# A change to a kernel

A Trainium2 kernel in raw Bass. Each change is traced through the code before it is run; then its result is given, and at the end why.

## The inputs

From the reference program:

~~~python
kernel_name = 'mk_seq_preln_d2_jaxref_r8_4a1d2a'
~~~

The reference program's inputs, by name, type and shape:

~~~text
L0_attn_hidden_states: float32 [2, 1024, 128]
L0_attn_Wq: float32 [128, 128]
L0_attn_bq: float32 [128]
L0_attn_Wk: float32 [128, 128]
L0_attn_bk: float32 [128]
L0_attn_Wv: float32 [128, 128]
L0_attn_bv: float32 [128]
L0_attn_rel_bias: float32 [32, 16]
L0_ffn_W_r: float32 [128, 128]
L0_ffn_W_k: float32 [128, 128]
L0_ffn_W_v: float32 [128, 128]
L0_ffn_mu_r: float32 [128]
L0_ffn_mu_k: float32 [128]
L1_attn_lmlg: float32 [128]
L1_attn_theta: float32 [128]
L1_attn_last_conv_init: float32 [128]
L1_attn_ln_w: float32 [128]
L1_attn_ln_b: float32 [128]
L1_attn_w1: float32 [128, 512]
L1_attn_b1: float32 [512]
L1_attn_w2: float32 [512, 128]
L1_attn_b2: float32 [128]
L1_ffn_gate_w: float32 [8, 128]
L1_ffn_w1: float32 [8, 352, 128]
L1_ffn_w3: float32 [8, 352, 128]
L1_ffn_w2: float32 [8, 128, 352]
~~~

## The kernel

This version passes the check below. Parts that the changes do not touch are left out, as marked.

~~~python
import concourse.bass as bass
from concourse import mybir
from concourse.alu_op_type import AluOpType as ALU
from contextlib import ExitStack
import numpy as np
F32 = mybir.dt.float32
F32R = mybir.dt.float32r
BF16 = mybir.dt.bfloat16
U32 = mybir.dt.uint32
ACT = mybir.ActivationFunctionType
AX = mybir.AxisListType
B, S, D = 2, 1024, 128
H = 16
DH = D // H
NB = 32
NBLK = S // 128
PAIRS = B * H // 2
BAND = 32
EPS = 1e-5
DIAG, EDGE, STEP, BASED = 0, 256, 416, 544
# ... lines 21 to 23 left out
ROW_STEP = 48
ROW_MAX = 51
# ... lines 26 to 31 stand in the diff
                  * np.float32(16)).astype(np.int32)
    return np.where(n < 16, n, np.minimum(large, NB - 1))
def bias_selectors():
    sel = np.zeros((NB, WCOLS), np.float32)
    for at, distances, base in ((DIAG, range(-127, 128), 0), (EDGE, range(1, 160), NB - 1), (STEP, [BAND] * 128, 0),
                                (BASED, range(-127, 128), NB - 1)):
# ... lines 38 to 41 left out
def step_rows():
    rows = np.zeros((14, 2 * S), np.float32)
# ... lines 44 to 48 left out
    rows[13, 160:176] = np.tile(np.arange(NBLK), 2)
    rows[13, 176:192] = np.tile(np.arange(NBLK), 2) + np.repeat(np.arange(2) - 64, NBLK)
    return rows
class Pair:
    def __init__(self, turn, r):
        self.turn, self.r = turn, r
        self.set = r % 3
        self.use = r // 3 + turn
# ... lines 57 to 61 left out
class Chain:
    def __init__(self, eng, sem, base=0):
        self.eng, self.sem, self.base, self.k = eng, sem, base, 0
    def mark(self, ins):
        self.k += 1
        return ins.then_inc(self.sem, 1)
    def settle(self):
        self.eng.wait_ge(self.sem, self.base + self.k)
AHEAD = 6
MAX_AT = 12
RING = 2 * 16 + 1
KB_BUFS = 4
# ... lines 74 to 79 stand in the diff
    if slot == 2 * MAX_AT:
        return None
    return divmod(slot - (1 if slot > 2 * MAX_AT else 0), 2)
def context_rows_out(sp, p, CT, CD, ctx_out):
    for a in range(2):
        for half in range(2):
            g = 32 * (2 * a + half)
            sp.dma_start(CD[bass.ds(p.n, 1), a, :, half * 512:half * 512 + 512].rearrange("o c t -> (o c) t"),
                         CT[g:g + VW, p.set, :]).then_inc(ctx_out[p.set], 16)
def context_in(sp, b, XT, XN, CD, ctx_in):
    at = b * (H * VW * S)
# ... lines 91 to 97 stand in the diff
    QD, KD = dram("q_parts", (B * D, 3, S), BF16), dram("k_parts", (B * D, 3, S), BF16)
    WD, WPD = dram("bias_vectors", (2 * H, WCOLS - EDGE)), dram("bias_parts", (2 * H, 3, NPARTS), BF16)
    SD = dram("step_rows", (2 * H, 5, S), BF16)
    MD = dram("row_maxima", (PAIRS, 2, 2, S), BF16)
    def sb(name, shape, dt=F32):
        return ctx.enter_context(nc.sbuf_tensor("sb_" + name, shape, dt))
    def pb(name, shape):
        return ctx.enter_context(nc.psum_tensor(name, shape, F32))
    def sem(name):
        return ctx.enter_context(nc.semaphore(name))
# ... lines 108 to 111 left out
    KRB = sb("key_rows_b", [5, 2 * S], BF16)
    DELTA = sb("far_bias", [128, 2 * H])
# ... lines 114 to 120 stand in the diff
    QO, KO = sb("q_operand", [128, 3, S], BF16), sb("k_operand", [128, 3, 2 * S], BF16)
    TT, TP = sb("bias_tables", [128, 3, 2, 160]), sb("bias_table_parts", [96, 3, 2, 192], BF16)
    VB = sb("v_operand", [128, 3, 2, NBLK, 32])
    P = sb("probs", [128, KB_BUFS, 2, S])
    KR, WR = P[0:5, 3, :, :].rearrange("r c t -> r (c t)"), P[0:2 * H, 2, 0, 0:BASED]
# ... lines 126 to 128 left out
    MR = sb("max_rows", [32, 128], BF16)
    PA = [pb(f"psA{n}", [128, 512]) for n in range(3)]
    PB = pb("psB", [128, 4 * 512])
    PV = pb("psV", [128, 512])
    names = ("w_in bias_in flip_in rows_in half_ready x_ve x_rstd xn_ready xt_psum xt_ready q_psum k_psum v_psum "
             "q_full k_full q_high k_high q_rest0 k_rest0 q_mid0 k_mid0 q_low0 k_low0 q_rest1 k_rest1 q_mid1 k_mid1 "
# ... lines 135 to 146 stand in the diff
    K_BANKS = (quarter(1), PA[0][:], quarter(1), quarter(0))
    V_BANKS = (quarter(2), PA[1][:], quarter(2), quarter(1))
    x_v = x.rearrange("b (n p) d -> p (b n) d", p=128)
    def load_keys(eng, p, heads=range(2)):
        for a in heads:
            at = p.n * (16 * 3 * S) + a * DH * 3 * S
# ... lines 153 to 158 left out
        do_pair(Pair(0, 0), first=True)
# ... lines 160 to 255 left out
        def do_pair(p, first=False, left=2):
# ... lines 257 to 279 left out
    def _(pool):
# ... lines 281 to 300 left out
        for c in (2, 3):
            for full, parts, high, rest, mid, low, out in ((QF, QP, "q_high", "q_rest1", "q_mid1", "q_low1", q_out),
# ... lines 303 to 306 left out
                pool.tensor_tensor(full, full, hi, ALU.subtract).then_inc(s[rest], 1)
                pool.wait_ge(s[rest], c - 1)
                pool.tensor_copy(mi, full).then_inc(s[mid], 1)
                pool.wait_ge(s[mid], c - 1)
                pool.tensor_tensor(lo, full, mi, ALU.subtract).then_inc(s[low], 1)
        pool.wait_ge(s["flip_in"], 32)
        pool.wait_ge(s["xn_ready"], 16)
        pool.tensor_tensor(X[:], X[:], BV[:].rearrange("p (o d) -> p o d", o=1).to_broadcast([128, 16, D]), ALU.add
                           ).then_inc(bv_added, 1)
# ... lines 316 to 326 stand in the diff
        for n in range(2):
            act.dma_start(REL[:, H * n:H * n + H], rel).then_inc(s["bias_in"], 16)
        act.dma_start(KR, rows_d[0:5, :]).then_inc(s["rows_in"], 16)
        act.wait_ge(s["rows_in"], 16)
        nc.scalar.copy(KRB[:], KR).then_inc(s["key_rows"], 1)
        act.wait_ge(s["w_psum"], 1)
        nc.scalar.copy(W[:, 0:512], PA[0][0:2 * H, :])
        nc.scalar.copy(W[:, 512:WCOLS], PA[1][0:2 * H, 0:WCOLS - 512]).then_inc(s["w_copied"], 1)
        nc.scalar.copy(DELTA[:], PA[2][:, 0:2 * H]).then_inc(s["far_ready"], 1)
        act.wait_ge(s["w_in"], 16 * 6)
        nc.scalar.activation(BQS[:], BQ[:], ACT.Identity, scale=DH ** -0.5).then_inc(s["bq_scaled"], 1)
# ... lines 338 to 369 left out
        def do_pair(p, first=False, left=2):
            for j in range(2 * NBLK):
                kb, a = j // 2, j % 2
                act.wait_ge(s["b_ready"], p.n * 16 + (j + 1))
# ... lines 374 to 381 left out
                ins.then_inc(s["exp_done"], 1)
                if j == 2 and not first:
# ... lines 384 to 390 stand in the diff
        pe.wait_ge(s["bias_in"], 16 * 3)
        for at, out in ((0, PA[0]), (512, PA[1])):
# ... lines 393 to 405 left out
        def project(c, what="qkv"):
# ... lines 407 to 421 left out
                nc.tensor.matmul(K_BANKS[c], WK[:], xt, start=True, stop=True).then_inc(s["k_psum"], 1)
# ... lines 423 to 437 left out
        def scores(turn, j, p, t, half, fresh=False):
# ... lines 439 to 471 left out
        def values(p, kb, piece):
            pe.wait_ge(s["exp_done"], p.n * 16 + (2 * kb + 2))
            at = 256 * piece
# ... lines 475 to 487 left out
        def max_transpose(turn, p, last=False):
            if not last:
                free_bank(turn, 2 * MAX_AT)
# ... lines 491 to 496 stand in the diff
        pe.wait_ge(s["flip_ready"], 4)
        pe.wait_ge(s["key_copies"], 32)
        pe.wait_ge(s["k_high"], 2)
        pe.wait_ge(s["v_read"], 2)
        for t in range(16 + AHEAD):
            turn, j = (Pair(0, -2), t + 16 - AHEAD) if t < AHEAD else (Pair(0, -1), t - AHEAD)
# ... lines 503 to 513 left out
        def do_pair(p, first=False, left=2):
            for j in range(2 * NBLK):
# ... lines 516 to 525 left out
                if not first:
                    for kb, piece in VALUES_AFTER.get(j, ()):
# ... lines 528 to 533 stand in the diff
                values(Pair(0, 15), kb, piece)
    @block.vector
    def _(dve):
        own = Chain(dve, s["own_v"])
# ... lines 538 to 602 left out
        def pair_max(p):
            dve.wait_ge(s["a_used"], p.n * 32 + 32)
            nc.vector.tensor_reduce(M[:], MX[:, p.set, :, :, :], AX.X, ALU.max).then_inc(s["m_step"], 1)
# ... lines 606 to 610 left out
            dve.wait_ge(s["m_step"], p.n * 2 + 2)
            nc.vector.scalar_tensor_tensor(MHL[:, 1, :, :], M[:], -1.0, MHL[:, 0, :, :],
                                           ALU.mult, ALU.subtract).then_inc(s["max_parts"], 1)
# ... lines 614 to 618 left out
        def do_pair(p, first=False, left=2):
            for j in range(2 * NBLK):
                q, t = next_tile(p, j, left)
                if q:
                    tile_max(q, t)
# ... lines 624 to 636 stand in the diff
      "turn3": 46, "xmt": 47, "logits": 48, "top": 49, "gap": 50, "gates": 51}
LAST = START[-1] + AT["gates"] + 3
TILES = 2 * SLOT_TILES
# ... lines 640 to 644 left out
def tail_weights(nc, ctx, w):
    def sb(name, shape, dt=F32):
        return ctx.enter_context(nc.sbuf_tensor("wt_" + name, shape, dt))
    t = {"r": sb("r", [D, D]), "k": sb("k", [D, D]), "v": sb("v", [D, D]),
         "mu": sb("mu", [D, 2]), "rows": sb("rows", [128, 6, D]), "ln": sb("ln", [D, 2]), "l1": sb("l1", [D, FF]),
         "b1": sb("b1", [128, 4]), "l2": sb("l2", [128, 4, D]), "gate": sb("gate", [D, NE]),
         "iota": sb("iota", [128, NE]), "tri": sb("tri", [128, 128]), "numbers": sb("numbers", [128, 192]), "lane": sb("lane", [128, 1]),
         "w1": sb("w1", [D, NE, HID]), "w3": sb("w3", [D, NE, HID]), "w2": sb("w2", [128, NE, 3, D])}
    loads = [(t["r"][:], w["W_r"]), (t["k"][:], w["W_k"]), (t["v"][:], w["W_v"]),
# ... lines 654 to 664 left out
    for n, name in enumerate(("lmlg", "theta", "init", "ln_w", "ln_b", "b2")):
        loads.append((t["rows"][:, n, :], w[name].partition_broadcast(128)))
# ... lines 667 to 678 stand in the diff
        return [ctx.enter_context(nc.semaphore(f"t_{name}{k}")) for k in range(n)]
    pos_ready, xm_out = sems("pos_ready", 2), sems("xm_out", CH)
    x_in, y_out = sems("x_in", RING_X), sems("y_out", RING_Y)
    y_in, stored = sems("y_in", 4), sems("stored", 2)
    ve_ready, rstd_ready, nb_ready = (sems(n, CH) for n in ("ve", "rstd", "nb"))
    XMD = [nc.dram_tensor(f"rows_x{h}", (S, D), F32, kind="Internal").ap() for h in range(2)]
# ... lines 685 to 693 stand in the diff
    XM = XN_ALL
    RS, ST = per_chunk("rs", [128, 64]), per_chunk("st", [128, 4, 6])
# ... lines 696 to 705 stand in the diff
    RW, EW = sb("rw", [128, 16]), sb("ew", [128, 16])
    E1, E2 = sb("e1", [128, 16, NE]), sb("e2", [128, 16, NE])
    E12 = sb("e12", [128, 2, HALF + 1, NE], BF16)
    TL, CUM, BASE, OH = (sb(n, [128, 2, NE]) for n in ("tl", "cum", "base", "one8"))
# ... lines 710 to 720 left out
    BANK = [ctx.enter_context(nc.psum_tensor(f"bank{n}", [128, 512], F32)) for n in range(8)]
    R0, R1 = BANK[0::2], BANK[1::2]
    U_PS, V_PS, HX_PS, Y_PS = BANK[0:4]
    RANK, WHO_PS = (R1[1], R1[3]), (R0[1], R0[3])
# ... lines 725 to 730 stand in the diff
        return tile[:].rearrange("p g d -> p (g d)")
# ... lines 732 to 738 stand in the diff
        n = slot - TILES_FROM - 2
# ... lines 740 to 743 left out
    def _(sp):
        context_rows_out(sp, Pair(0, 15), CT, CD, ctx_out)
        for n in range(3):
            sp.wait_ge(ctx_out[n], 64 + 64 * (6 - (n > 0)))
        context_in(sp, 1, XT, XN_ALL, CD, ctx_in)
        def rows_out(c):
            sp.wait_ge(s["xm"], c + 1)
# ... lines 751 to 760 left out
        def half_out(h):
            for n in range(4):
                i = HALF * h + 2 * n
                sp.wait_ge(s["weights"], CH + i // 2 + 1)
                sp.dma_start(out_v[:, i:i + 2, :], X[:, i:i + 2, :]).then_inc(stored[h], 16)
# ... lines 766 to 773 left out
    def _(pool):
        own = Chain(pool, s["own_p"])
        own.mark(pool.memset(MHALF[:], -0.5))
        own.mark(pool.memset(ONES[:], 1.0))
# ... lines 778 to 788 stand in the diff
        def gather(n):
# ... lines 790 to 798 left out
        def scatter(n):
            h, k = divmod(n, SLOT_TILES)
            pool.wait_ge(s["ys"], n + 1)
            pool.indirect_dma_start(YD[h], bass.IndirectOffsetOnAxis(PLACE[h][:, k:k + 1], 0), YS[:, n % RING_Y, :], None,
                                    bounds_check=2 * S - 1, oob_is_err=False).then_inc(y_out[n % RING_Y], 16)
        for slot in range(SLOTS):
            for c, k in chunks_at(slot):
                if k == AT["rstd1"]:
                    rstd(c, 0)
# ... lines 808 to 814 stand in the diff
                if k == AT["rstd4"]:
# ... lines 816 to 825 left out
                    gather(n + GATHERED)
# ... lines 827 to 838 stand in the diff
                                           bias=NB[c][:, w, g:g + 1])
            return ins
        def step(c, k):
            if k == AT["norm1"]:
# ... lines 843 to 866 stand in the diff
                nc.scalar.copy(flat(H2T[c]), R1[c][:]).then_inc(s["h2t"], 1)
# ... lines 868 to 881 stand in the diff
                nc.scalar.copy(flat(XMT[c]), R1[c][:]).then_inc(s["xmt"], 1)
            if k == AT["gap"]:
                act.wait_ge(s["gap"], c + 1)
                nc.scalar.activation(EX[c][:], DL[c][:], ACT.Tanh, scale=0.5).then_inc(s["gap_tanh"], 1)
# ... lines 886 to 891 left out
        def tile_turned(n):
            at = slice(0 if n >= 1 else 384, 512 if n + 2 < TILES else 384)
            if n <= TILES:
                act.wait_ge(s["hx_psum"], n + 3)
                nc.scalar.copy(HX[:, n % 3, at], HX_PS[:, at]).then_inc(s["hx"], 1)
        for slot in range(SLOTS):
# ... lines 898 to 901 left out
            for n in tile_at_slot(slot):
# ... lines 903 to 913 stand in the diff
            return ins
# ... lines 915 to 922 stand in the diff
                for g in GROUPS:
# ... lines 924 to 934 stand in the diff
                for g in GROUPS:
                    to, at = R1[c][:, 128 * g:128 * g + 128], slice(128 * g, 128 * g + 128)
                    nc.tensor.matmul(to, now[:, at], R1W[:], start=True, stop=False)
# ... lines 938 to 944 stand in the diff
            if k == AT["turn2"]:
                pe.wait_ge(s["xn4"], c + 1)
                transpose4(XN[c], R1[c]).then_inc(s["t4"], 1)
            if AT["up"] <= k < AT["up"] + 4:
# ... lines 949 to 955 stand in the diff
                                 ).then_inc(s["up_hid"], 1)
            if k == AT["down"]:
                pe.wait_ge(s["hid"], 4 * c + 4)
                for g in GROUPS:
                    to = R0[c][:, 128 * g:128 * g + 128]
# ... lines 961 to 964 left out
                ins.then_inc(s["l2_psum"], 1)
            if k == AT["turn3"]:
                pe.wait_ge(s["xm"], c + 1)
                transpose4(XM[:, 4 * c:4 * c + 4, :], R1[c]).then_inc(s["t5"], 1)
# ... lines 969 to 971 left out
                    ins = nc.tensor.matmul(R0[c][:, 8 * g:8 * g + 8], XMT[c][:, g, :], t["gate"][:], start=True, stop=True)
                ins.then_inc(s["logits"], 1)
        def ranks(h):
# ... lines 975 to 977 left out
            e, to = E12[:, h], RANK[h][:, 0:NE * (HALF + 1)]
# ... lines 979 to 1028 left out
        for slot in range(SLOTS):
# ... lines 1030 to 1038 left out
                tile_down(n)
    @block.vector
# ... lines 1041 to 1076 stand in the diff
                own.mark(V.bn_stats(ST[c][:, g, :], src[:, g, :]))
            own.settle()
            for g in GROUPS:
                own.mark(V.bn_aggr(MV[c][:, g, :], ST[c][:, g, :]))
            own.settle()
            ins = V.tensor_scalar(VE[c][:, 0, :], MV[c][:, :, 1], EPS, None, ALU.add)
            if second:
                own.mark(ins)
                ins = V.tensor_scalar(VE[c][:, 1, :], MV[c][:, :, 1], 1.0 + EPS, EPS * EPS, ALU.mult, ALU.add)
                own.settle()
            ins.then_inc(ve_ready[c], 1)
# ... lines 1088 to 1102 stand in the diff
                                         R0[c][:].rearrange("p (g h w) -> p g h w", g=4, w=DH),
                                         RS[c][:].rearrange("p (g h o) -> p g h o", g=4, o=1).to_broadcast([128, 4, H, DH]),
# ... lines 1105 to 1108 left out
            if k == AT["stats1"]:
                stats(c, X1[c])
# ... lines 1111 to 1118 stand in the diff
                own.settle()
            if k == AT["stats2"]:
                stats(c, X2[c], second=True)
# ... lines 1122 to 1141 stand in the diff
                stats(c, Y[c])
            if k == AT["norm4"]:
                shift(c, 2)
                own.mark(V.tensor_tensor(XY[c][:], X2[c][:], Y[c][:], ALU.add))
            if k == AT["x3"]:
                dve.wait_ge(s["l2_psum"], c + 1)
# ... lines 1148 to 1161 left out
                V.tensor_tensor(DL[c][:], M8[c][:, :, 1], M8[c][:, :, 0], ALU.subtract).then_inc(s["gap"], 1)
# ... lines 1163 to 1179 left out
                V.tensor_scalar(EW[:, 4 * c:4 * c + 4], EX[c][:], 0.5, 0.5, ALU.mult, ALU.add).then_inc(s["weights"], 1)
# ... lines 1181 to 1227 left out
            V.tensor_copy(TE[h][:], TEF[:]).then_inc(s["te"], 1)
# ... lines 1229 to 1268 left out
        for slot in range(SLOTS):
# ... lines 1270 to 1282 left out
def program(nc, a, out):
    ctx = ExitStack()
    with ctx:
        X = ctx.enter_context(nc.sbuf_tensor("x", [128, B * NBLK, D], F32))
        XT = ctx.enter_context(nc.sbuf_tensor("xn_T", [128, B * S], F32))
        XN = ctx.enter_context(nc.sbuf_tensor("xn", [128, 16, D], F32))
        CT = ctx.enter_context(nc.sbuf_tensor("context_T", [128, 3, 512], F32))
        ID = ctx.enter_context(nc.sbuf_tensor("sb_ident", [128, 128], F32))
        CD = nc.dram_tensor("context_rows", (PAIRS, 2, VW, S), F32, kind="Internal").ap()
# ... lines 1292 to 1308 stand in the diff
    from concourse import mybir as _mybir
    from concourse.bass_utils import run_bass_kernel_spmd as _run
# ... lines 1311 to 1332 left out
~~~

## The check

Each version is built for the chip and then run in the instruction-level simulator with its race detector on. The run must end, and the outputs must be finite and agree with the reference within bounds. A version can fail by a data race, a semaphore race, a deadlock, NaN or inf, wrong values, a read of memory that it has not written, or a refusal by the build. The simulator fills memory that was never written with NaN and refuses most reads of bytes that still belong to an earlier tile.

## Change 1, to the kernel above

~~~diff
--- before.py
+++ after.py
@@ -26,6 +26,7 @@
 ROWS = 53
 VW = DH + 1
 SLOT_TILES = 23
+ROUND = float(1.5 * 2 ** 23)
 def buckets(n):
     n = np.maximum(n, 0)
     large = 16 + (np.log(np.maximum(n, 1).astype(np.float32) / np.float32(16)) / np.float32(np.log(2.0))
@@ -74,6 +75,10 @@
 VALUES_AT = {4: ((0, 0),), 5: ((0, 1), (1, 0)), 6: ((1, 1),), 7: ((2, 0),), 8: ((2, 1),), 9: ((3, 0),), 10: ((3, 1),),
              11: ((4, 0),), 12: ((4, 1),), 13: ((5, 0),), 14: ((5, 1),), 15: ((6, 0),)}
 VALUES_AFTER = {0: ((6, 1),), 1: ((7, 0),), 2: ((7, 1),)}
+MIX_AT = {(14, 12): ("context", 0), (14, 13): ("context", 1), (15, 3): ("turn", 0), (15, 4): ("turn", 1),
+          (15, 5): ("keys", 0), (15, 6): ("gate", 0), (15, 7): ("keys", 1), (15, 8): ("values", 0), (15, 9): ("gate", 1),
+          (15, 11): ("values", 1)}
+GATE_AT = (7, 10)
 def ring_slot(j, half):
     return 2 * j + half + (1 if j >= MAX_AT else 0)
 def ring_use(slot):
@@ -91,7 +96,18 @@
     sp.dma_start(XT[:, b * S:b * S + S], bass.AP(CD.tensor, at, [[VW * S, H], [S, DH], [1, S]])).then_inc(ctx_in, 16)
     sp.dma_start(XN[0:H, NBLK * b:NBLK * b + NBLK, :].rearrange("h n d -> h (n d)"),
                  bass.AP(CD.tensor, at + DH * S, [[VW * S, H], [1, S]])).then_inc(ctx_in, 16)
-def attention_block(nc, ctx, io, X, XT, XN, CT, CD, ID, later_loads, loaded, bv_added, ctx_out, ctx_in):
+class Kept:
+    def __init__(self, nc, ctx):
+        def sb(name, shape):
+            return ctx.enter_context(nc.sbuf_tensor("kept_" + name, shape, F32))
+        self.ROWS = sb("rows", [128, 6, 512])
+        self.X2, self.A, self.HH = ([self.ROWS[:, n + c, :].rearrange("p (g d) -> p g d", d=D) for c in range(2)]
+                                    for n in (0, 2, 4))
+        self.R2W, self.K2W = sb("r_prev", [D, D]), sb("k_prev", [D, D])
+        self.MU1, self.B1 = sb("mu1", [128, 2]), sb("b1_sum", [128, 4])
+        self.CR, self.CI, self.CI2 = sb("cr", [128, D]), sb("ci", [128, D]), sb("ci2", [128, D])
+        self.W1, self.W2, self.W4, self.W5 = (sb(f"work{n}", [128, D]) for n in range(4))
+def attention_block(nc, ctx, io, X, XT, XN, CT, CD, ID, later_loads, loaded, bv_added, ctx_out, ctx_in, wt, kept):
     (x, Wq, bq, Wk, bk, Wv, bv, rel, ident_d, flip_d, sel_d, rows_d) = io
     def dram(name, shape, dt=F32):
         return nc.dram_tensor(name, shape, dt, kind="Internal").ap()
@@ -114,7 +130,8 @@
     W, WP = sb("bias_w", [2 * H, WCOLS]), sb("bias_w_parts", [2 * H, 3, BASED], BF16)
     STEPS = sb("steps", [2 * H, 5, S], BF16)
     VH = sb("v_by_pair", [128, PAIRS, NBLK, 16])
-    QP, KP = sb("q_split", [128, 2, 3, 512], BF16), sb("k_split", [128, 2, 3, 512], BF16)
+    QP, KP = (kept.ROWS[:, n:n + 3, :].rearrange("p a t -> p (a t)").bitcast(BF16)
+              .rearrange("p (c n t) -> p c n t", c=2, n=3) for n in (0, 3))
     QF, KF = sb("q_full", [128, 2, 512]), sb("k_full", [128, 2, 512])
     ST, MV = sb("ln_stats", [128, 16, 6]), sb("ln_mv", [128, 16, 2])
     VE, RSTD, MHALF = sb("ln_ve", [128, 16]), sb("ln_rstd", [128, 16]), sb("minus_half", [128, 16])
@@ -135,12 +152,26 @@
              "q_low1 k_low1 v_read w_psum w_copied far_ready w_high w_rest w_mid w_parts w_out wp_out "
              "key_rows key_copies steps_ready steps_out flip_ready vb_zero vb_ready a_ready a_used "
              "b_ready exp_done pv_done evac_done max_parts max_psum max_rows max_out max_in "
-             "bq_scaled m_step own_v flip_zero").split()
+             "bq_scaled m_step own_v flip_zero "
+             "m_ctx m_b1 m_sums m_x1 m_ve m_rstd m_xn m_turned m_xnt m_k m_r m_relu m_ka m_gate m_v m_ve2 m_rstd2 "
+             "m_weights m_gamma m_angle m_cosine").split()
     s = {n: sem(n) for n in names}
     x_in = [sem(f"x_in{n}") for n in range(4)]
     q_out, k_out = ([sem(f"{n}_out{c}") for c in range(4)] for n in "qk")
     ops_in = [sem(f"ops_in{n}") for n in range(3)]
     LOADS = 2 * (3 + 4 + 1) + 2 + 6
+    MXN = [sb(f"m_xn_{c}", [128, 4, D]) for c in range(2)]
+    X1 = [XT[:, S + 512 * m:S + 512 * m + 512].rearrange("p (g d) -> p g d", d=D) for m in range(2)]
+    XNT = [sb(f"m_xnt_{c}", [128, 513]) for c in range(2)]
+    RS, MST, MMV = sb("m_rs", [128, 2, 64]), sb("m_st", [128, 8, 6]), sb("m_mv", [128, 8, 2])
+    MVE, MRSTD = sb("m_ve", [128, 2, 2, 4]), sb("m_rstd", [128, 2, 2, 4])
+    R1W, K1W, L1W = wt["r"], wt["k"], wt["l1"]
+    TURNED, KEYS = (PA[1], PA[2]), (PA[0], PA[2])
+    GROUPS = range(4)
+    def quarter_of(bank):
+        return bank[:].rearrange("p (g d) -> p g d", g=4)
+    def keys_of(full, m):
+        return full[:, m, :].rearrange("p (g d) -> p g d", g=4)
     def quarter(n):
         return PB[:, 512 * n:512 * n + 512]
     Q_BANKS = (quarter(0), quarter(3), quarter(0), quarter(3))
@@ -316,11 +347,18 @@
         for dst, src in later_loads:
             pool.dma_start(dst, src).then_inc(loaded, 16)
         def do_pair(p, first=False, left=2):
-            if not first:
-                pool.wait_ge(s["b_ready"], p.n * 16)
             if left:
+                if not first:
+                    pool.wait_ge(s["b_ready"], p.n * 16)
                 values(p + 1)
         steady(pool, do_pair)
+        for m in range(2):
+            pool.wait_ge(s["m_ve"], m + 1)
+            pool.tensor_tensor(MRSTD[:, m, 0, :], MVE[:, m, 0, :], MHALF[:, 0:4], ALU.pow).then_inc(s["m_rstd"], 1)
+        for m in range(2):
+            pool.wait_ge(s["m_ve2"], m + 1)
+            pool.tensor_tensor(MRSTD[:, m, :, :], MVE[:, m, :, :], MHALF[:, 0:8].rearrange("p (w g) -> p w g", w=2),
+                               ALU.pow).then_inc(s["m_rstd2"], 1)
     @block.scalar
     def _(act):
         act.dma_start(SEL[:], sel_d).then_inc(s["bias_in"], 16)
@@ -384,7 +422,19 @@
                     evacuate(p + -1)
                 if j == MAX_AT - 1 and left:
                     max_copy(p + 1)
+                if p.n == 14 and j == 13:
+                    act.wait_ge(loaded, 16 * len(later_loads))
+                    nc.scalar.activation(kept.W1[:], wt["rows"][:, 0, :], ACT.Exp).then_inc(s["m_gamma"], 1)
+                    act.wait_ge(s["m_gamma"], 1)
+                    nc.scalar.activation(kept.W2[:], kept.W1[:], ACT.Exp, scale=-1.0).then_inc(s["m_gamma"], 1)
+                if p.n == 15 and j in GATE_AT:
+                    m = GATE_AT.index(j)
+                    act.wait_ge(s["m_r"], m + 1)
+                    nc.scalar.activation(MXN[m][:].rearrange("p g d -> p (g d)"), PA[1][:], ACT.Tanh, scale=0.5
+                                         ).then_inc(s["m_gate"], 1)
         steady(act, do_pair)
+        act.wait_ge(s["m_angle"], 1)
+        nc.scalar.activation(kept.W5[:], kept.W4[:], ACT.Sin, scale=float(2 * np.pi)).then_inc(s["m_cosine"], 1)
         evacuate(Pair(0, 15))
     @block.tensor
     def _(pe):
@@ -491,6 +541,50 @@
             pe.wait_ge(s["max_parts"], p.n + 1)
             nc.tensor.matmul(PA[2 * MAX_AT % 3][0:32, 0:128], MHL[:].rearrange("p a h t -> p (a h t)"), IDB[:],
                              start=True, stop=True).then_inc(s["max_psum"], 1)
+        def mix(what, m):
+            if what == "context":
+                if m == 0:
+                    pe.wait_ge(ctx_in, 32)
+                    pe.wait_ge(loaded, 16 * len(later_loads))
+                    for n in range(4):
+                        ins = nc.tensor.matmul(PA[1][:, 128 + n:129 + n], L1W[:, 128 * n:128 * n + 128], wt["ln"][:, 1:2],
+                                               start=True, stop=True)
+                    ins.then_inc(s["m_b1"], 1)
+                    for n in range(8):
+                        ins = nc.tensor.transpose(PA[1][:, 16 * n:16 * n + 16], XN[0:H, n, :], ID[0:H, 0:H])
+                    ins.then_inc(s["m_sums"], 1)
+                else:
+                    pe.wait_ge(s["max_rows"], 16)
+                for g in GROUPS:
+                    at = 512 * m + 128 * g
+                    ins = nc.tensor.transpose((PA[2], PA[0])[m][:, 128 * g:128 * g + 128], XT[:, at:at + 128], ID[:])
+                ins.then_inc(s["m_ctx"], 1)
+            if what == "turn":
+                pe.wait_ge(s["m_xn"], 4 * m + 4)
+                pe.wait_ge(s["m_x1"], 1)
+                pe.wait_ge(s["m_weights"], 6)
+                for g in GROUPS:
+                    ins = nc.tensor.transpose(TURNED[m][:, 128 * g:128 * g + 128], MXN[m][:, g, :], ID[:])
+                ins.then_inc(s["m_turned"], 1)
+            if what == "keys":
+                pe.wait_ge(s["m_xnt"], m + 1)
+                pe.wait_ge(s["m_x1"], 2)
+                nc.tensor.matmul(KEYS[m][:], K1W[:], XNT[m][:, 1:513], start=True, stop=False)
+                nc.tensor.matmul(KEYS[m][:], kept.K2W[:], XNT[m][:, 0:512], start=False, stop=True).then_inc(s["m_k"], 1)
+            if what == "gate":
+                if m:
+                    pe.wait_ge(s["m_gate"], m)
+                for g in GROUPS:
+                    to = PA[1][:, 128 * g:128 * g + 128]
+                    nc.tensor.matmul(to, XNT[m][:, 1 + 128 * g:129 + 128 * g], R1W[:], start=True, stop=False)
+                    ins = nc.tensor.matmul(to, XNT[m][:, 128 * g:128 * g + 128], kept.R2W[:], start=False, stop=True)
+                ins.then_inc(s["m_r"], 1)
+            if what == "values":
+                pe.wait_ge(s["m_ka"], m + 1)
+                for g in GROUPS:
+                    ins = nc.tensor.matmul(KEYS[m][:, 128 * g:128 * g + 128], keys_of(KF, m)[:, g, :], wt["v"][:],
+                                           start=True, stop=True)
+                ins.then_inc(s["m_v"], 1)
         for c in range(3):
             transposes(c)
             project(c)
@@ -528,6 +622,8 @@
                         values(p + -1, kb, piece)
                 for kb, piece in VALUES_AT.get(j, ()):
                     values(p, kb, piece)
+                if (p.n, j) in MIX_AT:
+                    mix(*MIX_AT[p.n, j])
         steady(pe, do_pair)
         for j in range(3):
             for kb, piece in VALUES_AFTER[j]:
@@ -624,13 +720,113 @@
                     if t == 15:
                         pair_max(q)
         steady(dve, do_pair)
+        V = nc.vector
+        dve.wait_ge(loaded, 16 * len(later_loads))
+        own.mark(V.tensor_scalar(kept.W4[:], wt["rows"][:, 1, :], float(0.5 / np.pi), 0.25, ALU.mult, ALU.add))
+        own.mark(V.tensor_scalar(kept.MU1[:], wt["mu"][:], -1.0, 1.0, ALU.mult, ALU.add))
+        own.mark(V.memset(XNT[0][:, 0:1], 0.0))
+        own.settle()
+        own.mark(V.tensor_scalar(kept.W5[:], kept.W4[:], ROUND, ROUND, ALU.add, ALU.subtract))
+        own.settle()
+        own.mark(V.tensor_tensor(kept.W5[:], kept.W4[:], kept.W5[:], ALU.subtract))
+        own.settle()
+        V.tensor_scalar(kept.W4[:], kept.W5[:], 0.4999999, -0.4999999, ALU.min, ALU.max).then_inc(s["m_angle"], 1)
+        for n, (now, prev) in enumerate(((R1W, kept.R2W), (K1W, kept.K2W))):
+            V.tensor_scalar(prev[:], now[:], kept.MU1[:, n:n + 1], None, ALU.mult).then_inc(s["m_weights"], 1)
+        dve.wait_ge(s["m_weights"], 2)
+        for n, now in enumerate((R1W, K1W)):
+            V.tensor_scalar(now[:], now[:], wt["mu"][:, n:n + 1], None, ALU.mult).then_inc(s["m_weights"], 1)
+        dve.wait_ge(s["m_b1"], 1)
+        V.tensor_scalar(L1W[:], L1W[:], wt["ln"][:, 0:1], None, ALU.mult).then_inc(s["m_weights"], 1)
+        V.tensor_tensor(kept.B1[:], wt["b1"][:], PA[1][:, 128:132], ALU.add).then_inc(s["m_weights"], 1)
+        dve.wait_ge(s["m_sums"], 1)
+        own.mark(V.reciprocal(RS[:].rearrange("p m h -> p (m h)"), PA[1][:, 0:128]))
+        own.settle()
+        dve.wait_ge(bv_added, 1)
+        def x1(m):
+            dve.wait_ge(s["m_ctx"], m + 1)
+            V.tensor_tensor(X1[m].rearrange("p g (h w) -> p g h w", w=DH),
+                            (PA[2], PA[0])[m][:].rearrange("p (g h w) -> p g h w", g=4, w=DH),
+                            RS[:, m, :].rearrange("p (g h o) -> p g h o", g=4, o=1).to_broadcast([128, 4, H, DH]),
+                            ALU.mult).then_inc(s["m_x1"], 1)
+            dve.wait_ge(s["m_x1"], m + 1)
+            own.mark(V.tensor_tensor(X1[m], X1[m], X[:, 4 * m:4 * m + 4, :], ALU.add))
+            own.settle()
+        def stats(m, src, second):
+            for g in GROUPS:
+                own.mark(V.bn_stats(MST[:, 4 * m + g, :], src[:, g, :]))
+            own.settle()
+            for g in GROUPS:
+                own.mark(V.bn_aggr(MMV[:, 4 * m + g, :], MST[:, 4 * m + g, :]))
+            own.settle()
+            var = MMV[:, 4 * m:4 * m + 4, 1]
+            ins = V.tensor_scalar(MVE[:, m, 0, :], var, EPS, None, ALU.add)
+            if second:
+                own.mark(ins)
+                ins = V.tensor_scalar(MVE[:, m, 1, :], var, 1.0 + EPS, EPS * EPS, ALU.mult, ALU.add)
+                own.settle()
+            ins.then_inc(s["m_ve2" if second else "m_ve"], 1)
+        def normed_group(m, src, dst, w):
+            for g in GROUPS:
+                yield V.tensor_scalar(dst[:, g, :], src[:, g, :], MMV[:, 4 * m + g, 0:1], MRSTD[:, m, w, g:g + 1],
+                                      ALU.subtract, ALU.mult)
+        for m in range(2):
+            x1(m)
+            stats(m, X1[m], False)
+        for m in range(2):
+            dve.wait_ge(s["m_rstd"], m + 1)
+            for ins in normed_group(m, X1[m], MXN[m], 0):
+                ins.then_inc(s["m_xn"], 1)
+        for m in range(2):
+            dve.wait_ge(s["m_turned"], m + 1)
+            V.tensor_copy(XNT[m][:, 1:513], TURNED[m][:]).then_inc(s["m_xnt"], 1)
+            if m == 0:
+                dve.wait_ge(s["m_xnt"], 1)
+                own.mark(V.tensor_copy(XNT[1][:, 0:1], XNT[0][:, 512:513]))
+                own.settle()
+        for m in range(2):
+            dve.wait_ge(s["m_k"], m + 1)
+            V.tensor_scalar(QF[:, m, :], KEYS[m][:], 0.0, None, ALU.max).then_inc(s["m_relu"], 1)
+            dve.wait_ge(s["m_relu"], m + 1)
+            V.tensor_tensor(KF[:, m, :], QF[:, m, :], QF[:, m, :], ALU.mult).then_inc(s["m_ka"], 1)
+        for m in range(2):
+            dve.wait_ge(s["m_gate"], m + 1)
+            dve.wait_ge(s["m_v"], m + 1)
+            own.mark(V.scalar_tensor_tensor(keys_of(QF, m), MXN[m][:], 1.0, quarter_of(KEYS[m]), ALU.add, ALU.mult))
+            own.settle()
+            own.mark(V.scalar_tensor_tensor(kept.X2[m], keys_of(QF, m), 0.5, X1[m], ALU.mult, ALU.add))
+            own.settle()
+            stats(m, kept.X2[m], True)
+        for m in range(2):
+            dve.wait_ge(s["m_rstd2"], m + 1)
+            for w, dst in ((1, kept.HH[m]), (0, kept.A[m])):
+                for ins in normed_group(m, kept.X2[m], dst, w):
+                    own.mark(ins)
+            own.settle()
+            for n, op in ((3, ALU.mult), (4, ALU.add)):
+                own.mark(V.tensor_tensor(kept.HH[m], kept.HH[m], wt["rows"][:, n, :].rearrange("p (o d) -> p o d", o=1)
+                                         .to_broadcast([128, 4, D]), op))
+                own.settle()
+        dve.wait_ge(s["m_gamma"], 2)
+        dve.wait_ge(s["m_cosine"], 1)
+        init = wt["rows"][:, 2, :]
+        own.mark(V.tensor_tensor(kept.CR[:], kept.W2[:], kept.W5[:], ALU.mult))
+        own.mark(V.tensor_tensor(kept.W1[:], kept.W2[:], kept.W2[:], ALU.mult))
+        own.mark(V.tensor_tensor(kept.W4[:], kept.W5[:], kept.W5[:], ALU.mult))
+        own.settle()
+        own.mark(V.tensor_tensor(kept.CI[:], kept.CR[:], init, ALU.mult))
+        own.mark(V.tensor_scalar(kept.W2[:], kept.W4[:], 2.0, -1.0, ALU.mult, ALU.add))
+        own.mark(V.tensor_tensor(kept.W5[:], kept.W1[:], init, ALU.mult))
+        own.settle()
+        own.mark(V.tensor_tensor(kept.CI2[:], kept.W5[:], kept.W2[:], ALU.mult))
+        own.settle()
 FF = 512
 NE, HID = 8, 352
 MROWS = (128, 128, 96)
 CH = 4
 HALF = NBLK
-ROUND = float(1.5 * 2 ** 23)
-START = (0, 3, 20, 23)
+START = (-22, -20, 0, 3)
+FIRST = (22, 22, 0, 0)
 AT = {"ctx": 0, "x1": 1, "stats1": 3, "rstd1": 5, "norm1": 6, "turn1": 8, "xnt": 9, "k_r": 10, "relu": 12, "v": 14,
       "x2": 15, "stats2": 17, "rstd2": 19, "norm2": 20, "spiral": 22, "prev": 24, "stats4": 26, "rstd4": 28,
       "norm4": 29, "turn2": 31, "h2t": 32, "up": 33, "down": 37, "x3": 40, "stats5": 41, "rstd5": 43, "norm5": 44,
@@ -667,12 +863,11 @@
     for m, rows in enumerate(MROWS):
         loads.append((t["w2"][0:rows, :, m, :], w["w2"][:, 128 * m:128 * m + rows, :].rearrange("e p d -> p e d")))
     return t, loads
-def tail_block(nc, ctx, t, n_loads, loaded, ident, X, XT, XN_ALL, CT, CD, bv_added, ctx_out, ctx_in, out):
+def tail_block(nc, ctx, t, kept, ident, X, XT, XN_ALL, CT, CD, ctx_out, ctx_in, out):
     def sb(name, shape, dt=F32):
         return ctx.enter_context(nc.sbuf_tensor("t_" + name, shape, dt))
-    names = ("own_v own_p sums xn1 t1 xnt k_psum r_psum relu ka gate_r v_psum h_norm a_norm hh prev "
-             "xn4 t4 h2t up_hid hid l2_psum xm t5 xmt logits gap gap_tanh weights mix_w l1_w b1_psum "
-             "b1_sum ones gamma angle cosine e12 ranks te "
+    names = ("own_v own_p sums xn1 t1 xnt k_psum r_psum relu ka gate_r v_psum h_norm a_norm prev "
+             "xn4 t4 h2t up_hid hid l2_psum xm t5 xmt logits gap gap_tanh weights ones e12 ranks te "
              "one_hots table hx_psum hx u_psum v_up silu hm y_psum ys own_a").split()
     s = {n: ctx.enter_context(nc.semaphore("t_" + n)) for n in names}
     def sems(name, n):
@@ -685,9 +880,12 @@
     YD = [nc.dram_tensor(f"rows_y{h}", (2 * S, D), F32, kind="Internal").ap() for h in range(2)]
     def per_chunk(name, shape):
         return [sb(f"{name}{c}", shape) for c in range(CH)]
-    X1, X2, XN, KR, KA, TH, A, HH, Y = (per_chunk(n, [128, 4, D]) for n in
-                                        ("x1", "x2", "xn", "kr", "ka", "th", "a", "hh", "y"))
-    XNT = per_chunk("xnt", [128, 513])
+    def second_batch(name, shape, first=(None, None)):
+        return list(first) + [sb(f"{name}{c}", shape) for c in (2, 3)]
+    XN, KR, KA, TH, Y = (per_chunk(n, [128, 4, D]) for n in ("xn", "kr", "ka", "th", "y"))
+    X1 = second_batch("x1", [128, 4, D])
+    X2, A, HH = (second_batch(n, [128, 4, D], first) for n, first in (("x2", kept.X2), ("a", kept.A), ("hh", kept.HH)))
+    XNT = second_batch("xnt", [128, 513])
     U, H2T, XMT, XY = KR, KR, KA, TH
     HIDT = [sb(f"hidt{n}", [128, 4, 512]) for n in range(2)]
     G = [sb(f"prev{n}", [128, 4, D]) for n in range(2)]
@@ -696,10 +894,8 @@
     MV, VE, RSTD, NB = (per_chunk(n, shape) for n, shape in (("mv", [128, 4, 2]), ("ve", [128, 2, 4]),
                                                              ("rstd", [128, 2, 4]), ("nb", [128, 2, 4])))
     MHALF, HOLD = sb("mhalf", [128, 8]), sb("hold", [128, 1])
-    R1W, R2W, K1W, K2W, L1W = t["r"], sb("r_prev", [D, D]), t["k"], sb("k_prev", [D, D]), t["l1"]
-    MU1, B1 = sb("mu1", [128, 2]), sb("b1_sum", [128, 4])
-    CR, CI, CI2 = sb("cr", [128, D]), sb("ci", [128, D]), sb("ci2", [128, D])
-    W1, W2, W4, W5 = (sb(f"work{n}", [128, D]) for n in range(4))
+    R1W, R2W, K1W, K2W, L1W, B1 = t["r"], kept.R2W, t["k"], kept.K2W, t["l1"], kept.B1
+    CR, CI, CI2 = kept.CR, kept.CI, kept.CI2
     TRI, ONES = sb("tri", [128, 128], BF16), sb("ones", [128, 128], BF16)
     LG, M8, I8 = per_chunk("lg", [128, 4, 8]), per_chunk("m8", [128, 4, 8]), [sb(f"i8{c}", [128, 4, 8], U32) for c in range(CH)]
     IF, DL, EX = per_chunk("if", [128, 4, 2]), per_chunk("dl", [128, 4]), per_chunk("ex", [128, 4])
@@ -725,6 +921,7 @@
     LMLG, THETA, INIT, LNW, LNB, B2 = (t["rows"][:, n, :] for n in range(6))
     GROUPS = range(4)
     COMBINE = SLOT_TILES + 8
+    MIXED = (2, 2, 0, 0)
     def wide(row):
         return row.rearrange("p (o d) -> p o d", o=1).to_broadcast([128, 4, D])
     def flat(tile):
@@ -732,7 +929,7 @@
     def quarter(bank):
         return bank[:].rearrange("p (g d) -> p g d", g=4)
     def chunks_at(slot):
-        return [(c, slot - START[c]) for c in range(CH) if START[c] <= slot <= START[c] + AT["gates"]]
+        return [(c, slot - START[c]) for c in range(CH) if START[c] + FIRST[c] <= slot <= START[c] + AT["gates"]]
     def half_at(slot, after):
         return [h for h in range(2) if slot == START[2 * h + 1] + AT["gates"] + (after, 1 + 2 * after)[h]]
     def tile_at_slot(slot):
@@ -778,11 +975,10 @@
         own.mark(pool.memset(E12[:, :, HALF:HALF + 1, :], 0.0))
         own.mark(pool.memset(OH[:], 1.0))
         own.mark(pool.memset(HM[:, :, HID:384], 0.0))
-        pool.wait_ge(loaded, 16 * n_loads)
         own.settle()
         pool.tensor_copy(TRI[:], t["tri"][:]).then_inc(s["ones"], 1)
         def rstd(c, n):
-            pool.wait_ge(ve_ready[c], n + 1)
+            pool.wait_ge(ve_ready[c], n + 1 - MIXED[c])
             w = 2 if n == 1 else 1
             pool.tensor_tensor(RSTD[c][:, 0:w, :], VE[c][:, 0:w, :], MHALF[:, 0:4 * w].rearrange("p (w g) -> p w g", w=w),
                                ALU.pow).then_inc(rstd_ready[c], 1)
@@ -808,7 +1004,6 @@
                 if k == AT["rstd2"]:
                     rstd(c, 1)
                 if k == AT["prev"] and c < 2:
-                    pool.wait_ge(s["hh"], c + 1)
                     own.mark(pool.tensor_tensor(G[c][:], HH[c][:], wide(CR[:]), ALU.mult))
                     own.settle()
                     pool.tensor_tensor(G[c][:], G[c][:], wide(CI2[:]), ALU.add).then_inc(s["prev"], 1)
@@ -827,12 +1022,6 @@
     @block.scalar
     def _(act):
         own = Chain(act, s["own_a"])
-        act.wait_ge(loaded, 16 * n_loads)
-        nc.scalar.activation(W1[:], LMLG, ACT.Exp).then_inc(s["gamma"], 1)
-        act.wait_ge(s["gamma"], 1)
-        nc.scalar.activation(W2[:], W1[:], ACT.Exp, scale=-1.0).then_inc(s["gamma"], 1)
-        act.wait_ge(s["angle"], 1)
-        nc.scalar.activation(W5[:], W4[:], ACT.Sin, scale=float(2 * np.pi)).then_inc(s["cosine"], 1)
         def normed(c, n, src, dst, w=0):
             for g in GROUPS:
                 ins = nc.scalar.activation(dst[:, g, :], src[:, g, :], ACT.Identity, scale=RSTD[c][:, w, g:g + 1],
@@ -843,24 +1032,24 @@
                 act.wait_ge(nb_ready[c], 1)
                 normed(c, 0, X1[c], XN[c]).then_inc(s["xn1"], 1)
             if k == AT["xnt"]:
-                act.wait_ge(s["t1"], c + 1)
+                act.wait_ge(s["t1"], c - 1)
                 if c % 2:
-                    act.wait_ge(s["xnt"], c)
+                    act.wait_ge(s["xnt"], c - 2)
                     own.mark(nc.scalar.copy(XNT[c][:, 0:1], XNT[c - 1][:, 512:513]))
                 nc.scalar.copy(XNT[c][:, 1:513], R0[c][:]).then_inc(s["xnt"], 1)
             if k == AT["relu"]:
-                act.wait_ge(s["k_psum"], c + 1)
+                act.wait_ge(s["k_psum"], c - 1)
                 nc.scalar.activation(flat(KR[c]), R0[c][:], ACT.Relu).then_inc(s["relu"], 1)
-                act.wait_ge(s["r_psum"], c + 1)
+                act.wait_ge(s["r_psum"], c - 1)
                 nc.scalar.activation(flat(TH[c]), R1[c][:], ACT.Tanh, scale=0.5).then_inc(s["gate_r"], 1)
-                act.wait_ge(s["relu"], c + 1)
+                act.wait_ge(s["relu"], c - 1)
                 nc.scalar.activation(flat(KA[c]), flat(KR[c]), ACT.Square).then_inc(s["ka"], 1)
             if k == AT["norm2"]:
                 act.wait_ge(nb_ready[c], 2)
                 normed(c, 1, X2[c], HH[c], w=1).then_inc(s["h_norm"], 1)
                 normed(c, 1, X2[c], A[c]).then_inc(s["a_norm"], 1)
             if k == AT["norm4"]:
-                act.wait_ge(nb_ready[c], 3)
+                act.wait_ge(nb_ready[c], 3 - MIXED[c])
                 normed(c, 2, Y[c], XN[c]).then_inc(s["xn4"], 1)
             if k == AT["h2t"]:
                 act.wait_ge(s["t4"], c + 1)
@@ -868,14 +1057,12 @@
             if AT["up"] <= k < AT["up"] + 4:
                 m = k - AT["up"]
                 act.wait_ge(s["up_hid"], 4 * c + m + 1)
-                if m == 0:
-                    act.wait_ge(s["b1_sum"], 1)
-                    if c >= 2:
-                        act.wait_ge(s["l2_psum"], c - 1)
+                if m == 0 and c >= 2:
+                    act.wait_ge(s["l2_psum"], c - 1)
                 nc.scalar.activation(HIDT[c % 2][:, m, :], (R0, R1)[m % 2][c][:], ACT.Silu, bias=B1[:, m:m + 1]
                                      ).then_inc(s["hid"], 1)
             if k == AT["norm5"]:
-                act.wait_ge(nb_ready[c], 4)
+                act.wait_ge(nb_ready[c], 4 - MIXED[c])
                 normed(c, 3, X[:, 4 * c:4 * c + 4, :], XM[:, 4 * c:4 * c + 4, :]).then_inc(s["xm"], 1)
             if k == AT["xmt"]:
                 act.wait_ge(s["t5"], c + 1)
@@ -903,11 +1090,6 @@
                 tile_turned(n)
     @block.tensor
     def _(pe):
-        pe.wait_ge(loaded, 16 * n_loads)
-        for m in range(4):
-            ins = nc.tensor.matmul(BANK[7][:, m:m + 1], t["l1"][:, 128 * m:128 * m + 128], t["ln"][:, 1:2],
-                                   start=True, stop=True)
-        ins.then_inc(s["b1_psum"], 1)
         def transpose4(src, dst):
             for g in GROUPS:
                 ins = nc.tensor.transpose(dst[:, 128 * g:128 * g + 128], src[:, g, :], ident[:])
@@ -915,8 +1097,6 @@
         def step(c, k):
             if k == AT["ctx"]:
                 pe.wait_ge(ctx_in, 32 * (c // 2) + 32)
-                if c == 3:
-                    pe.wait_ge(s["b1_sum"], 1)
                 for g in GROUPS:
                     at = 512 * c + 128 * g
                     nc.tensor.transpose(R0[c][:, 128 * g:128 * g + 128], XT[:, at:at + 128], ident[:])
@@ -924,11 +1104,10 @@
                     ins = nc.tensor.transpose(R1[c][:, 16 * g:16 * g + 16], XN_ALL[0:H, 4 * c + g, :], ident[0:H, 0:H])
                 ins.then_inc(s["sums"], 1)
             if k == AT["turn1"]:
-                pe.wait_ge(s["xn1"], c + 1)
+                pe.wait_ge(s["xn1"], c - 1)
                 transpose4(XN[c], R0[c]).then_inc(s["t1"], 1)
             if k == AT["k_r"]:
-                pe.wait_ge(s["xnt"], c + 1)
-                pe.wait_ge(s["mix_w"], 2)
+                pe.wait_ge(s["xnt"], c - 1)
                 prev, now = XNT[c][:, 0:512], XNT[c][:, 1:513]
                 nc.tensor.matmul(R0[c][:], K1W[:], now, start=True, stop=False)
                 nc.tensor.matmul(R0[c][:], K2W[:], prev, start=False, stop=True).then_inc(s["k_psum"], 1)
@@ -938,7 +1117,7 @@
                     ins = nc.tensor.matmul(to, prev[:, at], R2W[:], start=False, stop=True)
                 ins.then_inc(s["r_psum"], 1)
             if k == AT["v"]:
-                pe.wait_ge(s["ka"], c + 1)
+                pe.wait_ge(s["ka"], c - 1)
                 for g in GROUPS:
                     ins = nc.tensor.matmul(R0[c][:, 128 * g:128 * g + 128], KA[c][:, g, :], t["v"][:], start=True, stop=True)
                 ins.then_inc(s["v_psum"], 1)
@@ -949,7 +1128,6 @@
                 m = k - AT["up"]
                 if m == 0:
                     pe.wait_ge(s["h2t"], c + 1)
-                    pe.wait_ge(s["l1_w"], 1)
                 if m >= 2:
                     pe.wait_ge(s["hid"], 4 * c + m - 1)
                 nc.tensor.matmul((R0, R1)[m % 2][c][:], L1W[:, 128 * m:128 * m + 128], flat(H2T[c]), start=True, stop=True
@@ -1041,36 +1219,7 @@
     def _(dve):
         V = nc.vector
         own = Chain(dve, s["own_v"])
-        dve.wait_ge(loaded, 16 * n_loads)
-        own.mark(V.tensor_scalar(W4[:], THETA, float(0.5 / np.pi), 0.25, ALU.mult, ALU.add))
-        own.mark(V.tensor_scalar(MU1[:], t["mu"][:], -1.0, 1.0, ALU.mult, ALU.add))
-        for c in (0, 2):
-            own.mark(V.memset(XNT[c][:, 0:1], 0.0))
-        own.settle()
-        own.mark(V.tensor_scalar(W5[:], W4[:], ROUND, ROUND, ALU.add, ALU.subtract))
-        own.settle()
-        own.mark(V.tensor_tensor(W5[:], W4[:], W5[:], ALU.subtract))
-        own.settle()
-        V.tensor_scalar(W4[:], W5[:], 0.4999999, -0.4999999, ALU.min, ALU.max).then_inc(s["angle"], 1)
-        for n, (now, prev) in enumerate(((R1W, R2W), (K1W, K2W))):
-            own.mark(V.tensor_scalar(prev[:], now[:], MU1[:, n:n + 1], None, ALU.mult))
-        own.settle()
-        for n, now in enumerate((R1W, K1W)):
-            V.tensor_scalar(now[:], now[:], t["mu"][:, n:n + 1], None, ALU.mult).then_inc(s["mix_w"], 1)
-        dve.wait_ge(s["b1_psum"], 1)
-        V.tensor_scalar(L1W[:], L1W[:], t["ln"][:, 0:1], None, ALU.mult).then_inc(s["l1_w"], 1)
-        V.tensor_tensor(B1[:], t["b1"][:], BANK[7][:, 0:4], ALU.add).then_inc(s["b1_sum"], 1)
-        dve.wait_ge(s["gamma"], 2)
-        dve.wait_ge(s["cosine"], 1)
-        own.mark(V.tensor_tensor(CR[:], W2[:], W5[:], ALU.mult))
-        own.mark(V.tensor_tensor(W1[:], W2[:], W2[:], ALU.mult))
-        own.mark(V.tensor_tensor(W4[:], W5[:], W5[:], ALU.mult))
-        own.settle()
-        own.mark(V.tensor_tensor(CI[:], CR[:], INIT, ALU.mult))
-        own.mark(V.tensor_scalar(W2[:], W4[:], 2.0, -1.0, ALU.mult, ALU.add))
-        own.mark(V.tensor_tensor(W5[:], W1[:], INIT, ALU.mult))
-        own.settle()
-        own.mark(V.tensor_tensor(CI2[:], W5[:], W2[:], ALU.mult))
+        own.mark(V.memset(XNT[2][:, 0:1], 0.0))
         own.settle()
         def stats(c, src, second=False):
             for g in GROUPS:
@@ -1088,15 +1237,13 @@
         def shift(c, n):
             w = 2 if n == 1 else 1
             mean = MV[c][:, :, 0:1].rearrange("p g o -> p o g").to_broadcast([128, w, 4])
-            dve.wait_ge(rstd_ready[c], n + 1)
+            dve.wait_ge(rstd_ready[c], n + 1 - MIXED[c])
             V.scalar_tensor_tensor(NB[c][:, 0:w, :], mean, -1.0, RSTD[c][:, 0:w, :], ALU.mult, ALU.mult
                                    ).then_inc(nb_ready[c], 1)
         def step(c, k):
             x3 = X[:, 4 * c:4 * c + 4, :]
             if k == AT["x1"]:
-                dve.wait_ge(s["sums"], c + 1)
-                if c == 0:
-                    dve.wait_ge(bv_added, 1)
+                dve.wait_ge(s["sums"], c - 1)
                 own.mark(V.reciprocal(RS[c][:], R1[c][:, 0:64]))
                 own.settle()
                 own.mark(V.tensor_tensor(X1[c][:].rearrange("p g (h w) -> p g h w", w=DH),
@@ -1111,8 +1258,8 @@
             if k == AT["norm1"]:
                 shift(c, 0)
             if k == AT["x2"]:
-                dve.wait_ge(s["gate_r"], c + 1)
-                dve.wait_ge(s["v_psum"], c + 1)
+                dve.wait_ge(s["gate_r"], c - 1)
+                dve.wait_ge(s["v_psum"], c - 1)
                 own.mark(V.scalar_tensor_tensor(U[c][:], TH[c][:], 1.0, quarter(R0[c]), ALU.add, ALU.mult))
                 own.settle()
                 own.mark(V.scalar_tensor_tensor(X2[c][:], U[c][:], 0.5, X1[c][:], ALU.mult, ALU.add))
@@ -1122,20 +1269,21 @@
             if k == AT["norm2"]:
                 shift(c, 1)
             if k == AT["spiral"]:
-                dve.wait_ge(s["h_norm"], c + 1)
-                own.mark(V.tensor_tensor(HH[c][:], HH[c][:], wide(LNW), ALU.mult))
-                own.settle()
-                V.tensor_tensor(HH[c][:], HH[c][:], wide(LNB), ALU.add).then_inc(s["hh"], 1)
-                dve.wait_ge(s["hh"], c + 1)
                 if c < 2:
                     own.mark(V.tensor_tensor(U[c][:], HH[c][:], wide(CI[:]), ALU.add))
                 else:
+                    dve.wait_ge(s["h_norm"], c - 1)
+                    own.mark(V.tensor_tensor(HH[c][:], HH[c][:], wide(LNW), ALU.mult))
+                    own.settle()
+                    own.mark(V.tensor_tensor(HH[c][:], HH[c][:], wide(LNB), ALU.add))
+                    own.settle()
                     dve.wait_ge(s["prev"], c - 1)
                     own.mark(V.tensor_tensor(U[c][:], HH[c][:], G[c - 2][:], ALU.add))
                 own.settle()
                 own.mark(V.tensor_tensor(Y[c][:], U[c][:], HH[c][:], ALU.mult))
                 own.settle()
-                dve.wait_ge(s["a_norm"], c + 1)
+                if c >= 2:
+                    dve.wait_ge(s["a_norm"], c - 1)
                 own.mark(V.tensor_tensor(Y[c][:], Y[c][:], A[c][:], ALU.add))
                 own.settle()
             if k == AT["stats4"]:
@@ -1292,17 +1440,17 @@
         loaded, bv_added, ctx_in = (ctx.enter_context(nc.semaphore(n)) for n in ("loaded", "bv_added", "ctx_in"))
         ctx_out = [ctx.enter_context(nc.semaphore(f"ctx_out{n}")) for n in range(3)]
         weights, loads = tail_weights(nc, ctx, a)
+        kept = Kept(nc, ctx)
         with ExitStack() as attn:
             attention_block(nc, attn, [a[n] for n in ("x", "Wq", "bq", "Wk", "bk", "Wv", "bv", "rel", "ident",
                                                       "flip", "sel", "rows")], X, XT, XN, CT, CD, ID, loads, loaded,
-                            bv_added, ctx_out, ctx_in)
+                            bv_added, ctx_out, ctx_in, weights, kept)
         with nc.Block() as again:
             @again.gpsimd
             def _(pool):
                 pool.sem_clear(range(ctx_out[2].num + 1, 256))
         with ExitStack() as tail:
-            tail_block(nc, tail, weights, len(loads), loaded, ID, X, XT, XN, CT, CD, bv_added,
-                       ctx_out, ctx_in, out)
+            tail_block(nc, tail, weights, kept, ID, X, XT, XN, CT, CD, ctx_out, ctx_in, out)
 def kernel(**inputs):
     import numpy as _np
     import concourse.bacc as _bacc
~~~

### Trace

1. The hunks in order.
- `ROUND` moves up; `MIX_AT`, `GATE_AT` are new.
- `Kept` holds `ROWS` [128,6,512] (`X2` rows 0-1, `A` rows 2-3, `HH` rows 4-5), `R2W`, `K2W`, `MU1`, `B1`, `CR`, `CI`, `CI2`, `W1`, `W2`, `W4`, `W5`.
- `QP`, `KP` become bf16 views of `ROWS` rows 0-2 and 3-5.
- 21 new `m_` semaphores; `MXN`, `XNT`, `RS`, `MST`, `MMV`, `MVE`, `MRSTD`; `X1` aliases `XT[:, S:2S]`; banks `PA[0..2]` are reused.
- Pool: the `b_ready` wait moves under `left`; four `pow` ops follow.
- ACT: two `Exp` at (14,13), `Tanh` at (15,7) and (15,10), `Sin` after `steady`.
- PE: `mix`, called from `MIX_AT`.
- DVE: the mixing of chunks 0 and 1 after `steady`.
- Tail: `START`, `FIRST`, `MIXED`, counts lowered, the weight prologue removed, `kept` passed in.

2. Are the PA banks free when `mix` starts? The ring has 33 slots a pair, a multiple of 3, so slot s uses `PA[s % 3]`. The pair being scored runs `AHEAD` = 6 tiles early (the prologue scores tile t-6 at `Pair(0,-1)` and the first six at `Pair(0,-2)`). Pair 15's tiles therefore end during pair 14: tile 15 falls at j = 9 and tile 12 at j = 6, with slots 31 and 32 on `PA[1]` and `PA[2]`. `mix("context", 0)` at (14,12) writes `PA[1]` and `PA[2]` after only `ctx_in` and `loaded`. DVE `tile_max` reads those banks. The Trainium skill, PSUM page, states that two engines on one bank and quadrant collide, so an order is needed. The body of `scores`, the PE `do_pair` and the place of `max_transpose` are left out. A `pe.wait_ge(s["max_parts"], p.n + 1)` for pair 15 would cover it, since `pair_max` follows `tile_max` of t = 15. Whether it precedes j = 12's end is not printed; ACT runs `max_copy(p + 1)` at j = 11, which needs `max_psum` first. The printed lines do not decide this.

3. `PA[0]` (slot 24, 24 % 3 = 0) holds the max transpose of pair 15. `mix("context", 1)` waits `max_rows` 16, the sixteenth copy if `max_copy` increments once a pair; its body is left out.

4. `PA[1]` in "context" 0. The b1 matmuls write columns 128:132 and increment `m_b1`; eight transposes then write columns 0:128 and increment `m_sums`, with no wait between. DVE does `dve.wait_ge(s["m_b1"], 1)`, scales `L1W`, then reads `PA[1][:, 128:132]` for `kept.B1`. Only afterwards comes `dve.wait_ge(s["m_sums"], 1)`. Does anything put the `B1` read after the transposes? From `steady` on, the earlier DVE waits are `loaded`, `own`, `m_weights` 2 and those inside `steady`. The last of those inside `steady`, `m_step` in `pair_max` of pair 15, precedes `max_parts`, thus earlier on PE than `mix` or unrelated to it. `m_b1` fires on the fourth matmul only. The eight transposes write partitions 0:128 of the same bank, and the DVE read covers the same partitions. The bytes are disjoint (512:528 against 0:512 of the row), yet the same page reports the collision for disjoint columns as well and gives the rule of guarding by bank and quadrant. No printed line orders PE's writes against this DVE read. This is a bank conflict: DVE reaches `m_b1` early, having no tiles left after pair 15's maximum, and issues the read one 128-column op after `m_b1`, while PE runs eight fp32 transposes into that bank.

5. The passing code had the b1 product alone in `BANK[7]` and held the next writer with `if c == 3: pe.wait_ge(s["b1_sum"], 1)`. The new arrangement has no counterpart for the `m_sums` transposes; `m_weights` 6 holds only the later "turn".

6. Remaining bank uses. "turn" 0 writes `PA[1]` after `m_xn` 4 and `m_weights` 6; the reciprocal precedes `m_xn` through `own.settle()`. "turn" 1 writes `PA[2]` after `m_x1` 1, the reader of the context there. "keys" 0 writes `PA[0]` after `m_x1` 2. "gate" 0 has no wait of its own, but "keys" 0 ahead of it waited `m_xnt` 1, the copy out of `PA[1]`. "keys" 1 waits `m_xnt` 2, which frees `PA[2]`; the column `XNT[1][:, 0:1]` is settled before that copy issues. "gate" 1 waits `m_gate` 1. "values" m waits `m_ka` m+1, which follows `m_relu` m+1, the reader of `KEYS[m]`. Each closes on a quoted wait.

7. `MXN[m]` is overwritten by `Tanh` after `m_r` m+1; matmuls complete in order on PE, so the "turn" reads are done. `MVE[:, m, 0]` is rewritten by the second `stats` after DVE waited `m_rstd`. `MRSTD` is rewritten after `m_ve2`, later than `m_xn` through the PE chain. `MHALF` has 16 columns, enough for 0:8.

8. `m_weights`: two increments, a wait for 2 before any further one issues, four more, a wait for 6. Both values are met by fixed sets. `m_gamma` 1 then 2 likewise.

9. Deadlock? ACT at (15,7) waits `m_r` 1 from PE (15,6), which needs `b_ready`-side progress up to j = 6 only; (15,10) waits PE (15,9), which waits `m_gate` 1 from ACT (15,7). ACT's `m_angle` wait depends on DVE after `steady` and `loaded`. PE's `ctx_in` 32 at (14,12) needs batch 0's context load by SP, whose place is left out. No printed cycle.

10. `X1` in `XT[:, S:2S]` and `X2`/`A`/`HH` over `QP`/`KP`: earlier users are the projections and the `q_out`/`k_out` DMAs, long before; the tail's `context_in(sp, 1, ...)` overwrites `XT[:, S:]` in a later block. The ordering waits sit in omitted lines.

11. Tail counts. Chunks 0,1 begin at k = 22 (slots 0, 2). `ve_ready[0]` gets its first increment at stats4, and `rstd(c, 2)` waits 2+1-2 = 1; `nb_ready` 3-2 = 1 and 4-2 = 2 match. For c = 2, 3 `c - 1` gives 1, 2. `ctx_in` for c = 2 is 64; the semaphore lies before `ctx_out[2]` and survives the clear. `prev` for c = 0 comes at slot 2, read at slot 22. `half_at` and `TILES_FROM` depend on `START` through partly omitted lines: half 0 now ends at slot 31, earlier, with spacing 23 kept.

12. Space: the attention block gains `MXN` 4 KiB, `XNT` about 4 KiB and about 5 KiB of kept small tiles; `ROWS` replaces `QP`/`KP` at 12 KiB. The total cannot be formed. Semaphores grow by 21; the full count is not printed.

13. Weighing. The counts and the later bank handovers close. The fault that printed lines show is step 4: the DVE read of `PA[1][:, 128:132]` is unordered with the eight PE transposes into `PA[1]`, met at pair 14 on every schedule as a missing order. Step 2's open question would be of the same kind. A pass would need the detector to overlook disjoint columns in one bank. The forecast is a data race by PSUM bank conflict.

Verdict before the run: it fails with a data race (chance of passing: 27 in 100).

### Result

The version failed with a data race.

~~~text
PsumBankConflict: PSUM bank conflict (core 0): DVE READ(psA1) and the earlier PE WRITE(psA1) both use PSUM bank 1, partitions 0-31, and nothing orders them: the earlier instruction is PE instruction #2971 and engine DVE is only synchronized with PE instructions through #2963.
Prior Instruction I-5913 :  PE Matmult out=[dt.float32@psA1_set+112:[[512, 128], [1, 16]]] in=[dt.float32@sb_ident_set:[[128, 16], [1, 16]], dt.float32@xn_set+896:[[2048, 16], [1, 128]]] start_tensor_calc=True stop_tensor_calc=True is_transpose=True tile_size=(32, 128) tile_position=(0, 0)  update:S[m_sums]++1
Current Instruction I-8001 : DVE TensorTensor out=[dt.float32@kept_b1_sum_set:[[4, 128], [1, 4]]] in=[dt.float32@wt_b1_set:[[4, 128], [1, 4]], dt.float32@psA1_set+128:[[512, 128], [1, 4]]] op=AluOpType.add  update:S[m_weights]++1
~~~

## Trying a fix

Step 4 found it: DVE I-8001 reads `psA1` with PE known through #2963, while I-5913, #2971, is the eighth `m_sums` transpose. The wait must precede that read. Tail lag 2 also interleaves `hid`: chunk 0's `down` waits 4, its last piece is fifth; lag 3 cures it.

~~~diff
--- before.py
+++ after.py
@@ -739,6 +739,6 @@
         dve.wait_ge(s["m_b1"], 1)
         V.tensor_scalar(L1W[:], L1W[:], wt["ln"][:, 0:1], None, ALU.mult).then_inc(s["m_weights"], 1)
+        dve.wait_ge(s["m_sums"], 1)
         V.tensor_tensor(kept.B1[:], wt["b1"][:], PA[1][:, 128:132], ALU.add).then_inc(s["m_weights"], 1)
-        dve.wait_ge(s["m_sums"], 1)
         own.mark(V.reciprocal(RS[:].rearrange("p m h -> p (m h)"), PA[1][:, 0:128]))
         own.settle()
@@ -826,5 +826,5 @@
 CH = 4
 HALF = NBLK
-START = (-22, -20, 0, 3)
+START = (-22, -19, 0, 3)
 FIRST = (22, 22, 0, 0)
 AT = {"ctx": 0, "x1": 1, "stats1": 3, "rstd1": 5, "norm1": 6, "turn1": 8, "xnt": 9, "k_r": 10, "relu": 12, "v": 14,
~~~

Eight increments #2964 to #2971 are covered once `m_sums` is awaited; the next PE write to `PA[1]` waits `m_weights` 6, after the read. With `START[1]` at -19, chunk 1's first `up` shares slot 14 with chunk 0's fourth and follows it, if steps run in chunk order, so `hid` counts hold. Half 0 ends one slot later; omitted tile scheduling and hidden buffer handovers are the remaining risk. A pass is likelier than not. Chance of passing: 72 in 100.

The patched version passed the check.

The pass confirms the moved `m_sums` wait, which cures the conflict and gives up the overlap of the `B1` read with the transposes; the patched version was not run on a chip. `START[1]` at -19 was never tested alone, and the chunk order in its "last piece is fifth" guesses at left-out lines. "Eight increments #2964 to #2971" is false: they are eight transposes, and only the last increments `m_sums`. "The wait must precede that read" is too strict: a wait on PE for the `B1` read, placed before the first of the eight transposes, would order the two as well.

## Why change 1 failed

The deciding rule is in the Trainium skill, PSUM — Partial Sum Buffer: two engines on one bank and quadrant collide even at disjoint columns, so the guard goes by bank and quadrant. Before the change `BANK[7]` and `pe.wait_ge(s["b1_sum"], 1)` kept the next writer away. On a chip an overlap would raise `PSUM_COLLISION`, status 1004, and the reader mostly gets wrong data (not run).

The trace in hindsight. Step 4 decided it, and its byte ranges 512:528 and 0:512 recount. Step 5 named the lost `b1_sum` guard.

Steps 2, 4 and 11 each hold a false detail, and none changes the cause. Step 4 calls the op between `m_b1` and the read a 128-column op; it scales `L1W`, which is `[D, FF]`, 512 columns. Step 11 says the spacing 23 between the halves is kept; the old `START` (0, 3, 20, 23) ended them at slots 54 and 74, 20 apart, and the change makes it 31 and 54, 23 apart. Step 2 reads the prologue's `t - AHEAD` as a tile, but it is the step j, and `ring_slot(j, half)` counts by j. If `scores`, whose body is left out, passes its step j there, tile 15 at j = 9 takes slots 18 and 19, on `PA[0]` and `PA[1]`, not slots 31 and 32.

Steps 2, 3, 9, 10 and 12 rested on left-out lines, and the `TILES_FROM` part of step 11 likewise. The build accepted space and semaphore count, which settles step 12. The patched version leaves the lines of steps 2, 3 and 7 to 10 unchanged and, of those in step 6, moves only the `m_sums` wait, so the checker found them ordered.

Step 11 compared counts chunk by chunk and did not look at the order of increments where two chunks share `hid`. No run reports a result for the tail with `START[1]` = -20, so a fault there is likely from the printed lines but not shown; the patched version uses -19.

To carry over. When a change packs two PE results into one PSUM bank, each with its own semaphore, check that every VectorE or ScalarE access of that bank is ordered against each PE write to the same bank and quadrant, by a wait on one side or the other, even where the columns are disjoint.
